# A change to a kernel

A Trainium2 kernel in raw Bass. Each change is traced through the code before it is run; then its result is given, and at the end why.

## The inputs

From the reference program:

~~~python
kernel_name = 'mk_decoder_preln_d1_seqx_r4_ae3bd0'
~~~

The reference program's inputs, by name, type and shape:

~~~text
x: float32 [8, 256, 256]
ctx_1024: float32 [8, 77, 256]
mask_BxSxS2_bk1: bool [8, 256, 77]
L0_attn_W_q: float32 [256, 256]
L0_attn_W_k: float32 [256, 256]
L0_attn_W_v: float32 [256, 256]
L0_attn_W_o: float32 [256, 256]
L0_xattn_W_Q: float32 [256, 1024]
L0_xattn_W_K: float32 [256, 1024]
L0_xattn_W_V: float32 [256, 1024]
L0_xattn_W_O: float32 [1024, 256]
L0_ffn_W_fc: float32 [1024, 256]
L0_ffn_b_fc: float32 [1024]
L0_ffn_A_fc: float32 [16, 256]
L0_ffn_B_fc: float32 [1024, 16]
L0_ffn_W_proj: float32 [256, 1024]
L0_ffn_b_proj: float32 [256]
L0_ffn_A_proj: float32 [16, 1024]
L0_ffn_B_proj: float32 [256, 16]
~~~

## The kernel

This version passes the check below. Parts that the changes do not touch are left out, as marked.

~~~python
from contextlib import ExitStack
import numpy as np
import concourse.bass as bass
from concourse import mybir
P = 128
F32 = mybir.dt.float32
F32R = mybir.dt.float32r
BF16 = mybir.dt.bfloat16
U8 = mybir.dt.uint8
# ... lines 10 to 20 stand in the diff
    NB, T, D = x.shape
    QT = T // P
    KD = D // P
    H = 16
    DH = D // H
    HH = H // 2
# ... lines 27 to 31 left out
    R = Afc.shape[1]
    F = wfcT.shape[1]
    FM = F // P
    PAIR = 2 * S2
    W = 256
    STK = 3 * DH
    SX = STK + 2
    SCALE = float(DH) ** -0.5
    XSCALE = float(DX) ** -0.5
    with ExitStack() as ctx:
        def sb(name, shape, dt=F32):
            return ctx.enter_context(nc.sbuf_tensor(name, shape, dt))
        def sem(name):
            return ctx.enter_context(nc.semaphore(name))
        bank = ctx.enter_context(nc.psum_tensor("banks", [P, 8, 512], F32))
        def halves(b, w=W):
            return bank[:, b, :].rearrange("p (a n) -> p a n", n=w)
        ident = sb("ident", [P, P])
        ident_bf = sb("ident_bf", [P, P], BF16)
        causal_qk = sb("causal_qk", [P, 2, P], BF16)
# ... lines 52 to 57 left out
        KW = (XM - 1) * PAIR + W
        low_shapes = {"wqkv": [P, KD, 3 * D], "wo": [P, KD, D], "wq2": [P, KD, XD], "wo2": [P, XM, D],
                      "wfc": [P, KD, F], "wpj": [P, FM, D], "q2": [P, XM, T], "k2": [P, KW]}
        with ExitStack() as before:
            raws, raws_hi = ({name: before.enter_context(nc.sbuf_tensor(name + part, [P, int(np.prod(shape[1:]))], F32))
                              for name, shape in low_shapes.items()} for part in ("_raw", "_raw_hi"))
# ... lines 64 to 77 left out
        attn = sb("attn", [P, QT, D])
        attn_s = [v[:] for v in pair("attn", [P, KD, T])]
        rc_a = sb("rc_a", [P, QT, H])
        q_stack = sb("q_stack", [P, HH, T], F32R)
        k_stack = sb("k_stack", [P, HH, T], F32R)
        v_aug = sb("v_aug", [P, QT, H, 32])
# ... lines 84 to 90 stand in the diff
        x2 = sb("x2", [P, QT, D])
        st_b = sb("st_b", [P, QT, 6])
        mv_b = sb("mv_b", [P, QT, 2])
        rs_b = sb("rs_b", [P, QT, 1])
        xbT = pair("xbT", [P, KD, T])
        hid = q2
# ... lines 97 to 99 left out
        mask_bf = sb("mask_bf", [P, QT, 2, S2], BF16)
# ... lines 101 to 114 left out
        NS = NB * S2
# ... lines 116 to 129 left out
        wmax = sb("wmax", [P, 2, 2])
# ... lines 131 to 133 left out
        rot_dram = nc.dram_tensor("rot_dram", [2, 2, 2, P, T], F32, kind="Internal").ap()
        v2_dram = nc.dram_tensor("v2_dram", [NS, XD], F32, kind="Internal").ap()
        block = ctx.enter_context(nc.Block())
        trig_ld, const_ld, const_ok, k2_zero = sem("trig_ld"), sem("const_ld"), sem("const_ok"), sem("k2_zero")
        weights = ("qkv", "ctx", "wk", "wv", "wo", "fc", "pj", "wo2", "wq")
        w_ld = [sem(f"{w}_ld") for w in weights]
        w_hi = [sem(f"{w}_hi") for w in weights]
        w_lo = [sem(f"{w}_lo") for w in weights]
        kx_ps, kx_ok, kx_st = sem("kx_ps"), sem("kx_ok"), [sem(f"kx_st{g}") for g in range(2)]
        vx_ps, vx_ok, vx_st = sem("vx_ps"), sem("vx_ok"), sem("vx_st")
# ... lines 144 to 150 stand in the diff
        lna_st, lna_mv, lna_rs, xn_a_ok = sem("lna_st"), sem("lna_mv"), sem("lna_rs"), sem("xn_a_ok")
        xaT_ps, xaT_hi, xaT_lo = sem("xaT_ps"), sem("xaT_hi"), sem("xaT_lo")
        qk_ps, v_ps, v_ok = sem("qk_ps"), sem("v_ps"), sem("v_ok")
        trig, rot_ok, rot_hi, rot_lo = sem("trig"), sem("rot_ok"), sem("rot_hi"), sem("rot_lo")
        rot_st, stack_ld = sem("rot_st"), sem("stack_ld")
        shift_ld = [sem("shift_ld0"), sem("shift_ld1")]
        s_ps, s_max = sem("s_ps"), sem("s_max")
        m_split, mT_ps, mT_ok = sem("m_split"), sem("mT_ps"), sem("mT_ok")
        st_ps, p_ok, pv_ps, causal_ok = sem("st_ps"), sem("p_ok"), sem("pv_ps"), sem("causal_ok")
        u_ok, ut_ps, rca_ok, att_ok = sem("u_ok"), sem("ut_ps"), sem("rca_ok"), sem("att_ok")
        atT_ps, att_hi, att_lo = sem("atT_ps"), sem("att_hi"), sem("att_lo")
        lna_ve, lnb_ve = sem("lna_ve"), sem("lnb_ve")
        o_ps, x1_ok = sem("o_ps"), sem("x1_ok")
        lnb_st, lnb_mv, lnb_rs, xn_b_ok = sem("lnb_st"), sem("lnb_mv"), sem("lnb_rs"), sem("xn_b_ok")
        xbT_ps, xbT_hi, xbT_lo = sem("xbT_ps"), sem("xbT_hi"), sem("xbT_lo")
        mask_ld, mask_ok, k2_ld, v2_ld = sem("mask_ld"), sem("mask_ok"), sem("k2_ld"), sem("v2_ld")
        k2_hi, k2_lo = sem("k2_hi"), sem("k2_lo")
        q2_ps, q2_hi, q2_lo = sem("q2_ps"), sem("q2_hi"), sem("q2_lo")
        s2_ps, mx2_ok, sub_ok, e2_ok = sem("s2_ps"), sem("mx2_ok"), sem("sub_ok"), sem("e2_ok")
        sm2_ok, rc2_ok, nrm_ok = sem("sm2_ok"), sem("rc2_ok"), sem("nrm_ok")
        t2_ps, p2T_ok, c2_ps, c2_hi, c2_lo = (sem(n) for n in ("t2_ps", "p2T_ok", "c2_ps", "c2_hi", "c2_lo"))
        o2_ps, x2_ok, x2b_ok = sem("o2_ps"), sem("x2_ok"), sem("x2b_ok")
        fc_ps, gl_ok, hid_hi, hid_lo = sem("fc_ps"), sem("gl_ok"), sem("hid_hi"), sem("hid_lo")
        y_ps, y_ok, y_st = sem("y_ps"), sem("y_ok"), sem("y_st")
        def score_bank(h):
            return (h if h < 10 else h + 1) % 3
        MAX_BANKS = (1, 2)
        def shifted_bank(a, g):
            if a == 0 or g < 3:
                return 0, 1
            return (5, 2) if g % 2 else (0, 2)
        def elements(first, step, drain):
            def run(eng):
                first()
                for i in range(2, NB - 2):
                    step(i, i - 1, i + 1, i + 2)
                step(NB - 2, NB - 3, NB - 1, None)
                step(NB - 1, NB - 2, None, None)
                drain(NB - 1)
            return run
        STACK_DMAS = 16
        QKV_W, CTX_W, WK_W, WV_W, WO_W, FC_W, PJ_W, WO2_W, WQ_W = range(9)
# ... lines 193 to 196 left out
        def own_keys(v):
            return [v[64 * p:64 * p + DX, 0:XM * PAIR].rearrange("p (m a s) -> p m a s", a=2, s=S2)[:, :, p, :]
# ... lines 199 to 202 left out
        def load_raw(eng, k, *views):
            for dst, src in views:
                eng.dma_start(dst, src).then_inc(w_ld[k], 16)
        def tiles(k, n):
            return raw_of[k].rearrange("p (k n) -> p k n", n=n)
        def rows(w):
            return w.rearrange("(k p) n -> p k n", p=P)
        @block.sync
        def _(sp):
            def first_input():
                sp.dma_start(x_in[:], x[0].rearrange("(q p) d -> p q d", p=P)).then_inc(x_ld, 16)
            def weight(k):
                if k == QKV_W:
                    load_raw(sp, k, *[(tiles(k, 3 * D)[:, :, j * D:(j + 1) * D], rows(w))
                                      for j, w in enumerate((wqT, wkT, wvT))])
                elif k == FC_W:
                    sp.wait_ge(vx_ps, 2 * VT)
                    load_raw(sp, k, (tiles(k, F), rows(wfcT)))
                else:
                    source, n = {CTX_W: (ctxT, NS), WK_W: (wK, XD), WV_W: (wV, XD), WO_W: (woT, D), PJ_W: (wpjT, D),
                                 WO2_W: (wO, D), WQ_W: (wQ, XD)}[k]
                    load_raw(sp, k, (tiles(k, n), rows(source)))
# ... lines 225 to 227 left out
            def biases():
                sp.dma_start(bfc_t[:], bfc).then_inc(const_ld, 16)
                sp.dma_start(bpj_t[:], bpj.broadcast_to([P, D])).then_inc(const_ld, 16)
# ... lines 231 to 240 left out
            def store_rotated(n):
                sp.wait_ge(stack_ld, 16 * STACK_DMAS * n)
                sp.sem_inc(waited_sp, 1)
                for w in range(2):
                    for piece, done in ((0, rot_hi), (1, rot_lo)):
                        sp.wait_ge(done, 2 * n + w + 1)
# ... lines 247 to 249 left out
            def stacks(n, half):
                if half == 0:
                    sp.wait_ge(rot_st, 16 * 4 * (n + 1))
                    sp.sem_inc(waited_sp, 1)
                if not (isinstance(n, int) and n == 0):
                    sp.wait_ge(st_ps, HH * (n - 1) + HH // 2 * (half + 1))
                    sp.sem_inc(waited_sp, 1)
                part = slice(half * HH // 2, (half + 1) * HH // 2)
                for w, (stack, pieces, one) in enumerate(((q_stack, 0, 2 * DH), (k_stack, DH, 0))):
                    rows = rot_dram[w].rearrange("c j (i g p) t -> p (c j i) g t", g=HH, p=2)
                    for p in range(2):
                        at = 64 * p + pieces
                        sp.dma_start(stack[at:at + 2 * DH, part, :].bitcast(F32),
                                     rows[p, :, part]).then_inc(stack_ld, 16)
                        at = 64 * p + one
                        sp.dma_start(stack[at:at + DH, part, :].bitcast(F32),
                                     rows[p, 0:DH, part]).then_inc(stack_ld, 16)
# ... lines 267 to 270 left out
            def shifts(a, half):
                sp.wait_ge(mT_ok, 2 * a + half + 1)
                sp.sem_inc(waited_sp, 1)
                part = slice(half * HH // 2, (half + 1) * HH // 2)
                for p in range(2):
                    sp.dma_start(q_stack[64 * p + STK:64 * p + SX, part, :].bitcast(F32),
                                 mnegT[32 * half + p * HH:32 * half + (p + 1) * HH, :].bitcast(F32)).then_inc(shift_ld[half], 16)
# ... lines 278 to 298 left out
            def first():
# ... lines 300 to 329 left out
                weight(FC_W)
# ... lines 331 to 360 left out
            elements(first, step, drain)(sp)
        @block.gpsimd
        def _(pool):
            pool.memset(ident[:], 0.0)
            pool.memset(causal_qk[:], 0.0).then_inc(const_ok, 1)
# ... lines 366 to 373 stand in the diff
            pool.memset(v_aug[:], 0.0).then_inc(const_ok, 1)
# ... lines 375 to 383 stand in the diff
                pool.memset(lora_b, 0.0).then_inc(up_zero, 1)
                pool.dma_start(lora_a, Apj).then_inc(lora_rows_ld, 16)
                pool.wait_ge(up_zero, 2)
                for group in range(4):
                    pool.dma_start(lora_b[32 * group:32 * group + R, :], BfcT).then_inc(lora_rows_ld, 16)
# ... lines 389 to 392 left out
            def clear_keys():
                pool.wait_ge(vx_ps, 2 * VT)
                for v in k2:
                    last = pool.memset(v[:].bitcast(F32), 0.0)
                last.then_inc(k2_zero, 1)
# ... lines 398 to 401 left out
            def rotate(a, w):
# ... lines 403 to 406 left out
                pool.tensor_tensor(rot[:, w, 1, :], tcos[:, 1, :], tsin[:, 0, :], ALU.add).then_inc(rot_ok, 1)
# ... lines 408 to 416 left out
            def normalise(b, g):
                pool.wait_ge(rc2_ok, 4 * b + g + 1)
                pool.tensor_tensor(sc2[g % 2], sc2[g % 2],
                                   rc2[:, g % 2].rearrange("p g a -> p g a ()").broadcast_to([P, 4, 2, S2]),
                                   ALU.mult).then_inc(nrm_ok, 1)
            def causal(a, g):
                pool.wait_ge(p_ok, HH * a + g + 1)
                pool.sem_inc(waited_pool, 1)
                n = 2 * g % 8
                for h in (n, n + 1):
                    diagonal = probs[:, h, 0:2 * P].rearrange("p (c n) -> p c n", n=P)
                    last = pool.affine_select(out=diagonal, in_=diagonal, compare_op=ALU.is_ge, fill=0.0, base=0,
                                              pattern=[[0, 2], [1, P]], channel_multiplier=-1)
                last.then_inc(causal_ok, 1)
            def residual_bias(b):
# ... lines 432 to 435 left out
                for q in range(QT):
                    last = pool.tensor_tensor(x2b[:, q, :], x2[:, q, :], bpj_t[:], ALU.add)
                last.then_inc(x2b_ok, 1)
            def store_result(b):
                pool.wait_ge(y_ok, b + 1)
                pool.dma_start(out[b].rearrange("(q p) d -> p q d", p=P), y).then_inc(y_st, 16)
            def first():
                inverse_deviation(rs_a, lna_ve, lna_rs, 0)
                rotate(0, 0)
# ... lines 445 to 451 stand in the diff
                causal(0, 1)
                store_values(0)
                causal(0, 2)
                causal(0, 3)
                store_values(1)
# ... lines 457 to 464 left out
                clear_keys()
                inverse_deviation(rs_b, lnb_ve, lnb_rs, 0)
                rotate(2, 0)
                rotate(2, 1)
                normalise(0, 0)
# ... lines 470 to 476 stand in the diff
                causal(1, 2)
                causal(1, 3)
                causal(1, 4)
                inverse_deviation(rs_a, lna_ve, lna_rs, 3)
                causal(1, 5)
# ... lines 482 to 524 left out
        def _(pe):
            def product(dst, w, x_, first, last, **kw):
                pe.matmul(dst, w[0], x_[0], start=first, stop=False, **kw)
                pe.matmul(dst, w[0], x_[1], start=False, stop=False, **kw)
                return pe.matmul(dst, w[1], x_[0], start=False, stop=last, **kw)
            def both(pr, *index):
                return [v[index] for v in pr]
            def keys(m):
# ... lines 533 to 535 left out
                for half in range(2):
                    n = 2 * m + half
                    if n >= 4:
                        pe.wait_ge(kx_ok, n - 3)
                    for k in range(KD):
                        mm = product(bank[:, 3 + n % 4, 0:HS], both(wk2, slice(None), k, slice(m * P, m * P + P)),
                                     both(ctx_s, slice(None), k, slice(half * HS, (half + 1) * HS)),
                                     k == 0, k == KD - 1)
                    mm.then_inc(kx_ps, 1)
            def values2(t):
# ... lines 546 to 548 left out
                rows = min(P, NS - t * P)
                for half in range(2):
                    n = 2 * t + half
                    if n >= 4:
                        pe.wait_ge(vx_ok, n - 3)
                    for k in range(KD):
                        mm = product(bank[0:rows, 3 + n % 4, :], both(ctx_s, slice(None), k, slice(t * P, t * P + rows)),
# ... lines 556 to 563 stand in the diff
                    pe.wait_ge(lora_add, c)
                for j in range(2):
                    m = 2 * c + j
                    mm = pe.matmul(bank[:, 7, j * D:(j + 1) * D], lora_a[:, m * P:(m + 1) * P], x2[0:R, 1, :],
                                   start=True, stop=True)
                mm.then_inc(down_ps, 1)
            def transpose_a(a):
                if isinstance(a, int) and a == 0:
                    pe.wait_ge(const_ok, 7)
# ... lines 573 to 577 left out
                for k in range(KD):
                    for q in range(QT):
                        mm = pe.transpose(bank[:, 1, k * T + q * P:k * T + (q + 1) * P],
                                          xn_a[:, q, k * P:(k + 1) * P], ident[:])
                mm.then_inc(xaT_ps, 1)
            def project(a, w):
# ... lines 584 to 590 left out
                for j in range(2):
                    for k in range(KD):
                        mm = product(halves(2 - w)[:, j, :],
                                     both(wqkv, slice(None), k, slice(w * D + j * P, w * D + (j + 1) * P)),
                                     both(xaT, slice(None), k), k == 0, k == KD - 1)
                mm.then_inc(qk_ps, 1)
            def project_v(a):
                pe.wait_ge(trig, 2 * a + 1)
                for q in range(QT):
                    for k in range(KD):
                        mm = product(halves(2)[:, q, :], both(xaT, slice(None), k, slice(q * P, (q + 1) * P)),
                                     both(wqkv, slice(None), k, slice(2 * D, 3 * D)), k == 0, k == KD - 1)
                mm.then_inc(v_ps, 1)
            def scores(a, g, rotated):
# ... lines 605 to 608 left out
                        pe.wait_ge(xbT_lo, 2 * a - 1)
                elif g == 1:
                    pe.wait_ge(v_ok, a + 1)
                    pe.wait_ge(s_max, H * a + 1)
                else:
                    pe.wait_ge(s_max, H * a + (2 * g if g == 5 else 2 * g - 1))
# ... lines 615 to 632 stand in the diff
                mm.then_inc(mT_ps, 1)
            def shifted(a, g):
                if g % 4 == 0:
                    pe.wait_ge(shift_ld[g // 4], 16 * 2 * (a + 1))
                if g == 0:
                    pe.wait_ge(s_max, H * a + H)
                bk, back = shifted_bank(a, g)
                if g >= back and (a == 0 or g != 3):
                    pe.wait_ge(p_ok, HH * a + g + 1 - back)
                for k in (1, 0):
                    for p in range(2):
                        rows = slice(64 * p, 64 * p + SX)
                        mm = pe.matmul(halves(bk + p)[:, 1 - k, k * P:T], k_stack[rows, g, k * P:(k + 1) * P],
                                       q_stack[rows, g, k * P:T], start=(k == 1), stop=(k == 0), skip_group_check=True)
                mm.then_inc(st_ps, 1)
            def weigh(a, g):
                pe.wait_ge(causal_ok, HH * a + 2 * g + 2)
# ... lines 650 to 654 left out
                dst = halves(2)[:, g % 2, :]
                for j in range(4):
                    pe.matmul(dst[32 * j:32 * j + 32, :], v_aug[:, 0, 4 * g + j, :],
                              probs[:, (4 * g + j) % 8, P:3 * P], start=True, stop=False, skip_group_check=True)
                for j in range(4):
                    mm = pe.matmul(dst[32 * j:32 * j + 32, P:T], v_aug[:, 1, 4 * g + j, :],
                                   probs[:, (4 * g + j) % 8, 0:P], start=False, stop=True, skip_group_check=True)
                mm.then_inc(pv_ps, 1)
            def turn_a(a):
                pe.wait_ge(u_ok, 2 * a + 2)
                for q in range(QT):
                    for g in range(4):
                        mm = pe.transpose(bank[:, q, g * P:(g + 1) * P], unnorm[:, g, q * P:(q + 1) * P], ident[:])
                mm.then_inc(ut_ps, 1)
            def turn_back_a(a):
                pe.wait_ge(att_ok, a + 1)
                for k in range(KD):
                    for q in range(QT):
                        mm = pe.transpose(bank[:, 0, k * T + q * P:k * T + (q + 1) * P],
                                          attn[:, q, k * P:(k + 1) * P], ident[:])
                mm.then_inc(atT_ps, 1)
            def output_a(a):
# ... lines 677 to 680 left out
                for q in range(QT):
                    for k in range(KD):
                        mm = product(halves(0)[:, q, :], both(attn_s, slice(None), k, slice(q * P, (q + 1) * P)),
                                     both(wo, slice(None), k), k == 0, k == KD - 1)
                mm.then_inc(o_ps, 1)
            def transpose_b(b, n):
                pe.wait_ge(xn_b_ok, 2 * b + n + 1)
                for k in range(KD):
                    for q in range(QT):
                        mm = pe.transpose(bank[:, 7 * n, k * T + q * P:k * T + (q + 1) * P],
                                          xn_b[:, q, k * P:(k + 1) * P], ident[:])
                mm.then_inc(xbT_ps, 1)
            def queries(b, g):
# ... lines 694 to 700 left out
                for c in range(2):
                    m = 2 * g + c
                    for k in range(KD):
                        mm = product(halves(3 + g)[:, c, :], both(wq2, slice(None), k, slice(m * P, (m + 1) * P)),
                                     both(xbT, slice(None), k), k == 0, k == KD - 1)
                mm.then_inc(q2_ps, 1)
            def scores2(b, g):
                if g == 0:
                    pe.wait_ge(q2_lo, 4 * b + 2)
                    pe.wait_ge(mask_ok, b + 1)
                    pe.wait_ge(k2_lo, 2 * b + 2)
                else:
                    pe.wait_ge(sub_ok, 4 * b + g)
# ... lines 714 to 722 stand in the diff
                                     skip_group_check=True)
                mm.then_inc(s2_ps, 1)
            def transpose2(b, g):
                pe.wait_ge(nrm_ok, 4 * b + g + 1)
                if g == 0:
                    pe.wait_ge(q2_lo, 4 * b + 4)
                else:
                    pe.wait_ge(c2_lo, 4 * b + g)
                for c in range(2):
                    for p in range(2):
                        for q in range(QT):
                            mm = pe.transpose(bank[0:S2, 5 + c, p * T + q * P:p * T + (q + 1) * P],
                                              sc2[g % 2][:, c * QT + q, p, :], ident[:])
                mm.then_inc(t2_ps, 1)
            def weigh2(b, g):
# ... lines 738 to 740 left out
                for c in range(2):
                    for j in range(4):
                        col = (2 * g + c) * P + 32 * j
                        mm = pe.matmul(halves(5)[32 * j:32 * j + 32, c, :], v2[:, col:col + 32],
                                       p2T[:, 2 * c + j // 2, :], start=True, stop=True, skip_group_check=True)
                mm.then_inc(c2_ps, 1)
            def output2(b, g):
                if g == 0:
# ... lines 749 to 755 stand in the diff
                    m = 2 * g + c
                    for q in range(QT):
                        mm = product(halves(7)[:, q, :], both(c2, slice(None), c, slice(q * P, (q + 1) * P)),
                                     both(wo2, slice(None), m), m == 0 and q == 0, m == XM - 1,
                                     skip_group_check=True)
                mm.then_inc(o2_ps, 1)
            def narrow(b):
# ... lines 763 to 766 left out
                for k in range(KD):
                    for piece in range(2):
                        mm = pe.matmul(bank[:, 7, 0:T], up_a[:, k, :], xbT[piece][:, k, :],
                                       start=(k == 0 and piece == 0), stop=(k == KD - 1 and piece == 1))
                mm.then_inc(up_ps, 1)
            def hidden(b, g):
                if g == 0:
# ... lines 774 to 780 stand in the diff
                    dst = halves(3 + g)[:, c, :]
                    for k in range(KD):
                        for piece in range(2):
                            pe.matmul(dst, wfc[0][:, k, m * P:(m + 1) * P], xbT[piece][:, k, :],
                                      start=(k == 0 and piece == 0), stop=False)
                    mm = pe.matmul(dst, up_b[:, m * P:(m + 1) * P], up_x[:], start=False, stop=True)
                mm.then_inc(fc_ps, 1)
            def project_down(b, g):
# ... lines 789 to 791 left out
                for c in range(2):
                    m = 2 * g + c
                    for q in range(QT):
                        mm = product(halves(7)[:, q, :], both(hid, slice(None), m, slice(q * P, (q + 1) * P)),
                                     both(wpj, slice(None), m), m == 0 and q == 0, m == FM - 1,
                                     skip_group_check=True)
                if g == 3:
                    mm.then_inc(y_ps, 1)
            def first():
                transpose_a(0)
                project(0, 0)
                project(0, 1)
                project_v(0)
                keys(0)
                transpose_a(1)
                keys(1)
                project(1, 0)
# ... lines 809 to 814 stand in the diff
                scores(0, 1, 2)
                scores(0, 2, 2)
                keys(6)
                scores(0, 3, 2)
                scores(0, 4, 2)
                transpose_max(0, 0)
# ... lines 821 to 859 left out
                scores(1, 1, 3)
                scores2(0, 1)
                scores(1, 2, 3)
                transpose2(0, 0)
                lora_down(3)
                scores(1, 3, 3)
# ... lines 866 to 871 stand in the diff
                scores2(0, 3)
                transpose_max(1, 0)
                scores(1, 5, 3)
                transpose2(0, 2)
                output2(0, 1)
                scores(1, 6, 3)
                weigh2(0, 2)
                scores(1, 7, 3)
                transpose2(0, 3)
                output2(0, 2)
                weigh2(0, 3)
                transpose_max(1, 1)
                output2(0, 3)
                shifted(1, 0)
                shifted(1, 1)
                shifted(1, 2)
                shifted(1, 3)
# ... lines 889 to 1029 left out
        def _(act):
            def split_hi(k):
                if k == PJ_W:
                    act.wait_ge(lora_add, 4)
# ... lines 1034 to 1037 left out
            def keys(m):
                for half in range(2):
                    n = 2 * m + half
                    act.wait_ge(kx_ps, n + 1)
                    act.activation(k_slots[m][:, half * HS:(half + 1) * HS], bank[:, 3 + n % 4, 0:HS],
                                   ACT.Copy).then_inc(kx_ok, 1)
            def values2(t):
                rows = min(P, NS - t * P)
                if t == 0:
                    act.wait_ge(kx_st[0], K_STORES[0])
                for half in range(2):
                    n = 2 * t + half
                    act.wait_ge(vx_ps, n + 1)
                    act.activation(v_stage[t][0:rows, half * 512:(half + 1) * 512], bank[0:rows, 3 + n % 4, :],
                                   ACT.Copy).then_inc(vx_ok, 1)
            def copy(dst, src, done):
                act.activation(dst, src, ACT.Copy).then_inc(done, 1)
            def xaT_part(a):
                act.wait_ge(xaT_ps, a + 1)
                act.wait_ge(v_ps, a)
                copy(xaT[0][:].rearrange("p k t -> p (k t)"), bank[:, 1, :], xaT_hi)
# ... lines 1059 to 1067 left out
            def maxima(a, half):
                act.wait_ge(mT_ps, 2 * a + half + 1)
                act.wait_ge(shift_ld[half], 16 * 2 * a)
                copy(mnegT[32 * half:32 * half + H, :], bank[0:H, MAX_BANKS[half], 0:T], mT_ok)
            def exponentials(a, g, rotated):
                act.wait_ge(st_ps, HH * a + g + 1)
# ... lines 1074 to 1079 left out
                bk = shifted_bank(a, g)[0]
                n = 2 * g % 8
                act.activation(probs[:, n:n + 2, :], bank[:, bk:bk + 2, P:4 * P], ACT.Exp,
                               scale=SCALE).then_inc(p_ok, 1)
# ... lines 1084 to 1088 left out
            def attention_hi(a):
                act.wait_ge(atT_ps, a + 1)
                copy(attn_s[0].rearrange("p k t -> p (k t)"), bank[:, 0, :], att_hi)
            def xbT_part(b, n):
                act.wait_ge(xbT_ps, 2 * b + n + 1)
                act.wait_ge(fc_ps if n == 0 else q2_ps, 4 * b + 4 * n)
                copy(xbT[0][:].rearrange("p k t -> p (k t)"), bank[:, 7 * n, :], xbT_hi)
# ... lines 1096 to 1104 left out
            def exponentials2(b, g):
                act.wait_ge(sub_ok, 4 * b + g + 1)
                act.activation(sc2[g % 2], sc2[g % 2], ACT.Exp, scale=XSCALE).then_inc(e2_ok, 1)
            def probabilities2(b, g):
# ... lines 1109 to 1113 left out
                copy(p2T.rearrange("p (c a) t -> p c (a t)", c=2), bank[0:S2, 5:7, :], p2T_ok)
# ... lines 1115 to 1118 left out
            def narrow(b):
                act.wait_ge(up_ps, b + 1)
                act.wait_ge(fc_ps, 4 * b)
                copy(up_x[:], bank[:, 7, 0:T], up_hi)
            def hidden(b, g):
# ... lines 1124 to 1131 left out
                for c in range(2):
                    m = 2 * g + c
                    last = act.activation(gl[:, g % 2, c, :], halves(3 + g)[:, c, :], ACT.Gelu,
                                          scale=wscale[:, 0:1], bias=bfc_t[:, m:m + 1])
                last.then_inc(gl_ok, 1)
# ... lines 1137 to 1306 left out
        def _(dve):
            def split_lo(k):
                dve.wait_ge(w_hi[k], 1)
                dve.tensor_tensor(split_to[k][1], raw_of[k], split_to[k][0].bitcast(F32),
                                  ALU.subtract).then_inc(w_lo[k], 1)
            def largest(n, k):
                dve.wait_ge(w_ld[k], 16)
# ... lines 1314 to 1326 stand in the diff
                    dve.tensor_scalar(w, w, ROUND, QMAX, ALU.subtract, ALU.min).then_inc(wstep[n], 1)
                elif k == FC_W:
                    dve.tensor_scalar(split_to[k][0], w, -QMAX - 1.0, None, ALU.max).then_inc(wstep[n], 1)
                else:
                    dve.tensor_scalar(w, w, -QMAX - 1.0, wscale[:, n:n + 1], ALU.max, ALU.mult).then_inc(wstep[n], 1)
            def up_weights():
                dve.wait_ge(up_zero, 1)
                dve.wait_ge(lora_ld, 16 * 2)
                for group in range(4):
                    last = dve.tensor_copy(up_a[:, :, 32 * group:32 * group + R], up_raw[:])
                last.then_inc(up_a_ok, 1)
# ... lines 1338 to 1344 stand in the diff
                dve.tensor_copy(up_b, lora_b).then_inc(up_b_ok, 1)
                dve.wait_ge(up_b_ok, 2)
                low(up_b[64:96, :], lora_b[64:96, :], up_b[64:96, :], up_b_ok)
            def narrow_lo(b):
                dve.wait_ge(up_hi, b + 1)
# ... lines 1350 to 1356 stand in the diff
            def statistics(src, st, mv, rs, sems, ve_ok, n):
                st_ok, mv_ok, rs_ok, xn_ok = sems
                for q in range(QT):
                    last = dve.bn_stats(st[:, q, :], src[:, q, :])
                last.then_inc(st_ok, 1)
                dve.wait_ge(st_ok, n + 1)
                dve.sem_inc(waited_dve, 1)
                for q in range(QT):
                    last = dve.bn_aggr(mv[:, q, :], st[:, q, :])
                last.then_inc(mv_ok, 1)
                dve.wait_ge(mv_ok, n + 1)
                dve.tensor_scalar(rs[:], mv[:, :, 1:2], EPS, None, ALU.add).then_inc(ve_ok, 1)
            def norm(src, xn, mv, rs, sems, n):
                st_ok, mv_ok, rs_ok, xn_ok = sems
                dve.wait_ge(rs_ok, n + 1)
                for q in range(QT):
                    last = dve.tensor_scalar(xn[:, q, :], src[:, q, :], mv[:, q, 0:1], rs[:, q, :],
                                             ALU.subtract, ALU.mult)
                last.then_inc(xn_ok, 1)
            def low(dst, src, hi, done):
                dve.tensor_tensor(dst, src, hi.bitcast(F32), ALU.subtract).then_inc(done, 1)
# ... lines 1378 to 1385 left out
            def xaT_part(a):
                dve.wait_ge(xaT_hi, a + 1)
                low(xaT[1][:].rearrange("p k t -> p (k t)"), bank[:, 1, :],
                    xaT[0][:].rearrange("p k t -> p (k t)"), xaT_lo)
            def rotary(a, w):
# ... lines 1391 to 1400 left out
                for dst, table in ((tcos, cos_t), (tsin, sin_t)):
                    last = dve.tensor_tensor(dst, halves(2 - w),
                                             table[:].rearrange("p t -> p () t").broadcast_to([P, 2, T]), ALU.mult)
                last.then_inc(trig, 1)
            def maxima(a, h):
# ... lines 1406 to 1426 stand in the diff
                dve.reciprocal(rc_a[:], u[:, :, :, DH]).then_inc(rca_ok, 1)
                dve.wait_ge(rca_ok, a + 1)
                for q in range(QT):
                    last = dve.tensor_tensor(attn[:, q, :].rearrange("p (h d) -> p h d", h=H), u[:, q, :, 0:DH],
                                             rc_a[:, q].rearrange("p h -> p h ()").broadcast_to([P, H, DH]), ALU.mult)
                last.then_inc(att_ok, 1)
            def attention_lo(a):
                dve.wait_ge(att_hi, a + 1)
                low(attn_s[1].rearrange("p k t -> p (k t)"), bank[:, 0, :],
                    attn_s[0].rearrange("p k t -> p (k t)"), att_lo)
            def residual_a(a):
# ... lines 1438 to 1440 left out
                dve.tensor_tensor(x1[:], halves(0), x_res[:], ALU.add).then_inc(x1_ok, 1)
            def context_keys(b):
                for p, (lo, raw, hi) in enumerate(zip(own_keys(k2[1]), own_keys(raws["k2"]), own_keys(k2[0]))):
                    dve.wait_ge(k2_hi, 2 * b + p + 1)
                    low(lo, raw, hi, k2_lo)
            def mask_bias(b):
                dve.wait_ge(mask_ld, 16 * (b + 1))
                dve.wait_ge(s2_ps, 4 * b)
                for q in range(QT):
                    last = dve.tensor_scalar(mask_bf[:, q], mask_u8[:, q:q + 1, :].broadcast_to([P, 2, S2]),
                                             NEG, None, ALU.mult)
                last.then_inc(mask_ok, 1)
# ... lines 1453 to 1460 left out
            def xbT_part(b, n):
                dve.wait_ge(xbT_hi, 2 * b + n + 1)
                low(xbT[1][:].rearrange("p k t -> p (k t)"), bank[:, 7 * n, :],
                    xbT[0][:].rearrange("p k t -> p (k t)"), xbT_lo)
            def queries(b, g):
                dve.wait_ge(q2_hi, 4 * b + g + 1)
                low(q2[1][:, 2 * g:2 * g + 2], halves(3 + g), q2[0][:, 2 * g:2 * g + 2], q2_lo)
            def softmax2(b, g):
                r = g % 2
                dve.wait_ge(s2_ps, 4 * b + g + 1)
                ps = bank[:, 3:5, :].rearrange("p c (q n) -> p (c q) n", q=2)[:, :, 0:PAIR] \
                    .rearrange("p g (a s) -> p g a s", a=2)
                dve.tensor_reduce(mx2[:, r], ps, AX_X, ALU.max).then_inc(mx2_ok, 1)
# ... lines 1474 to 1478 left out
                dve.tensor_tensor(sc2[r], ps, mx2[:, r].rearrange("p g a -> p g a ()").broadcast_to([P, 4, 2, S2]),
                                  ALU.subtract).then_inc(sub_ok, 1)
            def sums2(b, g):
                r = g % 2
                dve.wait_ge(e2_ok, 4 * b + g + 1)
                dve.tensor_reduce(sm2[:, r], sc2[r], AX_X, ALU.add).then_inc(sm2_ok, 1)
                dve.wait_ge(sm2_ok, 4 * b + g + 1)
                dve.reciprocal(rc2[:, r], sm2[:, r]).then_inc(rc2_ok, 1)
            def context_lo(b, g):
                dve.wait_ge(c2_hi, 4 * b + g + 1)
                low(c2[1][:], halves(5), c2[0][:], c2_lo)
            def residual_b(b):
                dve.wait_ge(o2_ps, 4 * b + 4)
                dve.wait_ge(x2b_ok, b)
                dve.tensor_tensor(x2[:], halves(7), x1[:], ALU.add).then_inc(x2_ok, 1)
            def hidden_lo(b, g):
                dve.wait_ge(hid_hi, 4 * b + g + 1)
                low(hid[1][:, 2 * g:2 * g + 2], gl[:, g % 2], hid[0][:, 2 * g:2 * g + 2], hid_lo)
            def result(b):
# ... lines 1498 to 1500 left out
                dve.tensor_tensor(y, halves(7), x2b, ALU.add).then_inc(y_ok, 1)
            def first():
# ... lines 1503 to 1514 left out
                largest(1, PJ_W)
# ... lines 1516 to 1527 left out
                scale(1, PJ_W)
# ... lines 1529 to 1552 left out
                norm_b(0, 0)
                rotary(2, 0)
                xbT_part(0, 0)
                context_keys(0)
                mask_bias(0)
                queries(0, 0)
# ... lines 1559 to 1564 stand in the diff
                queries(0, 2)
                maxima(1, 2)
                sums2(0, 0)
                queries(0, 3)
                maxima(1, 3)
                softmax2(0, 1)
                maxima(1, 4)
                maxima(1, 5)
# ... lines 1573 to 1578 stand in the diff
                split_max(1, 0)
# ... lines 1580 to 1586 stand in the diff
                maxima(1, 10)
                maxima(1, 11)
                sums2(0, 3)
                maxima(1, 12)
                maxima(1, 13)
                context_lo(0, 2)
                maxima(1, 14)
# ... lines 1594 to 1600 stand in the diff
                norm_b(0, 1)
                quantise(0, FC_W, 1)
                xbT_part(0, 1)
                quantise(0, FC_W, 2)
                up_rows()
                context_keys(1)
# ... lines 1607 to 1728 left out
def rotary_tables(tokens, head_width, repeat):
    half = head_width // 2
    theta = np.float32(10000.0) ** (np.float32(-2.0) * np.arange(half, dtype=np.float32) / np.float32(head_width))
    angles = np.arange(tokens, dtype=np.float32)[None, :] * theta.astype(np.float32)[:, None]
    rows = [np.repeat(f(angles).astype(np.float32), repeat, axis=0) for f in (np.cos, np.sin)]
    return rows
def kernel(x, ctx_1024, mask_BxSxS2_bk1, L0_attn_W_q, L0_attn_W_k, L0_attn_W_v, L0_attn_W_o, L0_xattn_W_Q,
# ... lines 1736 to 1739 left out
    H = 16
# ... lines 1741 to 1768 left out
~~~

## The check

Each version is built for the chip and then run in the instruction-level simulator with its race detector on. The run must end, and the outputs must be finite and agree with the reference within bounds. A version can fail by a data race, a semaphore race, a deadlock, NaN or inf, wrong values, a read of memory that it has not written, or a refusal by the build. The simulator fills memory that was never written with NaN and refuses most reads of bytes that still belong to an earlier tile.

## Change 1, to the kernel above

~~~diff
--- before.py
+++ after.py
@@ -10,11 +10,11 @@
 ALU = mybir.AluOpType
 ACT = mybir.ActivationFunctionType
 AX_X = mybir.AxisListType.X
-RMAX = bass.bass_isa.ReduceOp.max
 EPS = 1e-5
 QMAX = 127.0
 ROUND = 12582912.0
 NEG = -float(2.0 ** 100)
+HUGE = 3.0e38
 LORA_SCALE = 2.0
 def decoder_layer(nc, x, ctxT, mask, wqT, wkT, wvT, woT, wQ, wK, wV, wO, wfcT, bfc, Afc, BfcT,
                   wpjT, bpj, Apj, BpjT, cos, sin, out):
@@ -84,7 +84,7 @@
         probs = sb("probs", [P, 8, 3 * P])
         tcos = probs[:, 0:4, :].rearrange("p a b -> p (a b)")[:, 0:2 * T].rearrange("p (j t) -> p j t", j=2)
         tsin = probs[:, 4:8, :].rearrange("p a b -> p (a b)")[:, 0:2 * T].rearrange("p (j t) -> p j t", j=2)
-        mneg = sb("mneg", [P, 3, 2, HH])
+        mneg = sb("mneg", [P, 2, 2, HH])
         mneg_s = sb("mneg_s", [P, 2, QT, 2, 2, HH // 2], F32R)
         mnegT = sb("mnegT", [64, T], F32R)
         x1 = sb("x1", [P, QT, D])
@@ -144,7 +144,7 @@
         lora_ld, lora_rows_ld, down_ps, lora_add = sem("lora_ld"), sem("lora_rows_ld"), sem("down_ps"), sem("lora_add")
         up_zero, up_a_ok, up_b_ok = sem("up_zero"), sem("up_a_ok"), sem("up_b_ok")
         up_ps, up_hi, up_lo = sem("up_ps"), sem("up_hi"), sem("up_lo")
-        wmax_ok, wmax_all = [sem("fc_max"), sem("pj_max")], [sem("fc_max_all"), sem("pj_max_all")]
+        wmax_ok, wmax_ps = [sem("fc_max"), sem("pj_max")], [sem("fc_max_ps"), sem("pj_max_ps")]
         wstep = [sem("fc_step"), sem("pj_step")]
         waited_sp, waited_dve, waited_pool = sem("waited_sp"), sem("waited_dve"), sem("waited_pool")
         x_ld, xres_ld = sem("x_ld"), sem("xres_ld")
@@ -366,8 +366,8 @@
             pool.wait_ge(const_ok, 1)
             pool.affine_select(out=ident[:], in_=ident[:], compare_op=ALU.not_equal, fill=1.0, base=0,
                                pattern=[[-1, P]], channel_multiplier=1).then_inc(const_ok, 1)
-            pool.affine_select(out=causal_qk[:], in_=causal_qk[:], compare_op=ALU.is_ge, fill=NEG, base=0,
-                               pattern=[[0, 2], [-1, P]], channel_multiplier=1).then_inc(const_ok, 1)
+            pool.affine_select(out=causal_qk[:, 1], in_=causal_qk[:, 1], compare_op=ALU.is_ge, fill=NEG, base=0,
+                               pattern=[[-1, P]], channel_multiplier=1).then_inc(const_ok, 1)
             pool.wait_ge(const_ok, 2)
             pool.tensor_copy(ident_bf[:], ident[:]).then_inc(const_ok, 1)
             pool.memset(half_a[:], -0.5)
@@ -375,9 +375,6 @@
             pool.wait_ge(const_ok, 5)
             pool.memset(v_aug[:, :, :, DH:DH + 1], 1.0).then_inc(const_ok, 1)
             pool.memset(k_stack[:].bitcast(F32), 1.0).then_inc(const_ok, 1)
-            def quantiser(n):
-                pool.wait_ge(wmax_ok[n], 1)
-                pool.partition_all_reduce(wmax[:, n, 1:2], wmax[:, n, 0:1], P, RMAX).then_inc(wmax_all[n], 1)
             def lora_rows():
                 pool.wait_ge(kx_st[1], K_STORES[1])
                 pool.memset(up_a[:].bitcast(F32), 0.0).then_inc(up_zero, 1)
@@ -445,7 +442,6 @@
                 rotate(0, 1)
                 inverse_deviation(rs_a, lna_ve, lna_rs, 1)
                 rotate(1, 0)
-                quantiser(1)
                 rotate(1, 1)
                 lora_rows()
                 causal(0, 0)
@@ -470,7 +466,6 @@
                 normalise(0, 1)
                 normalise(0, 2)
                 normalise(0, 3)
-                quantiser(0)
                 inverse_deviation(rs_b, lnb_ve, lnb_rs, 1)
                 causal(1, 0)
                 causal(1, 1)
@@ -556,8 +551,16 @@
                                      both(wfc, slice(None), k, slice(half * 512, (half + 1) * 512)),
                                      k == 0, k == KD - 1)
                     mm.then_inc(vx_ps, 1)
+            def spread_largest(n):
+                pe.wait_ge(wmax_ok[n], 1)
+                if n == 1:
+                    pe.wait_ge(const_ok, 7)
+                else:
+                    pe.wait_ge(lora_add, 4)
+                pe.transpose(bank[:, 7, 0:P], wmax[:, n, 0:1].broadcast_to([P, P]), ident[:]).then_inc(wmax_ps[n], 1)
             def lora_down(c):
                 if c == 0:
+                    pe.wait_ge(wstep[1], 1)
                     pe.wait_ge(lora_ld, 16 * 2)
                     pe.wait_ge(lora_rows_ld, 16 * 5)
                 else:
@@ -615,18 +618,15 @@
                 if g == 6:
                     pe.wait_ge(mT_ok, 2 * a + 1)
                 banks = (score_bank(2 * g), score_bank(2 * g + 1))
-                for bk in banks:
-                    pe.matmul(bank[:, bk, P:3 * P], ident_bf[:], causal_qk[:].rearrange("p a n -> p (a n)"),
-                              start=True, stop=False, skip_group_check=True)
                 for q in (1, 0):
                     for p in range(2):
                         rows = slice(64 * p, 64 * p + STK)
                         keys_q = (q + 1) * P
                         mm = pe.matmul(halves(banks[p])[:, 1 - q, 0:keys_q], q_stack[rows, g, q * P:(q + 1) * P],
-                                       k_stack[rows, g, 0:keys_q], start=False, stop=(q == 0), skip_group_check=True)
+                                       k_stack[rows, g, 0:keys_q], start=(q == 1), stop=(q == 0), skip_group_check=True)
                 mm.then_inc(s_ps, 1)
             def transpose_max(a, half):
-                pe.wait_ge(m_split, 6 * a + 3 * half + 3)
+                pe.wait_ge(m_split, 4 * a + 2 * half + 2)
                 for q in range(QT):
                     mm = pe.transpose(bank[0:H, MAX_BANKS[half], q * P:(q + 1) * P],
                                       mneg_s[:, half, 1 - q].rearrange("p a c h -> p (a c h)").bitcast(F32), ident[:])
@@ -714,9 +714,8 @@
                 for c in range(2):
                     m = 2 * g + c
                     dst = halves(3 + c)
-                    for q in range(QT):
-                        pe.matmul(dst[:, q, 0:PAIR], ident_bf[:], mask_bf[:, q].rearrange("p a s -> p (a s)"),
-                                  start=(q == 0), stop=False, skip_group_check=True)
+                    pe.matmul(dst[:, :, 0:PAIR], ident_bf[:], mask_bf[:].rearrange("p q a s -> p q (a s)"),
+                              start=True, stop=False, skip_group_check=True)
                     for q in range(QT):
                         mm = product(dst[:, q, :], both(q2, slice(None), m, slice(q * P, (q + 1) * P)),
                                      both(k2, slice(None), slice(m * PAIR, m * PAIR + W)), False, q == QT - 1,
@@ -749,7 +748,7 @@
                     pe.wait_ge(y_ok, b)
                     if isinstance(b, int) and b == 0:
                         pe.wait_ge(w_lo[WO2_W], 1)
-                        pe.wait_ge(lora_add, 4)
+                        pe.wait_ge(wstep[0], 1)
                 pe.wait_ge(c2_hi, 4 * b + g + 1)
                 pe.wait_ge(c2_lo, 4 * b + g + 1)
                 for c in range(2):
@@ -774,7 +773,7 @@
                     pe.wait_ge(c2_lo, 4 * b + 4)
                     pe.wait_ge(up_lo, b + 1)
                     if isinstance(b, int) and b == 0:
-                        pe.wait_ge(wstep[0], 5)
+                        pe.wait_ge(wstep[0], 6)
                         pe.wait_ge(up_b_ok, 3)
                 for c in range(2):
                     m = 2 * g + c
@@ -809,6 +808,7 @@
                 keys(2)
                 keys(3)
                 project(1, 1)
+                spread_largest(1)
                 keys(4)
                 scores(0, 0, 2)
                 keys(5)
@@ -866,6 +866,7 @@
                 weigh2(0, 0)
                 scores2(0, 2)
                 scores(1, 4, 3)
+                spread_largest(0)
                 transpose2(0, 1)
                 output2(0, 0)
                 weigh2(0, 1)
@@ -1314,13 +1315,15 @@
                 dve.tensor_reduce(wmax[:, n, 0:1], raw_of[k], AX_X, ALU.max,
                                   apply_absolute_value=True).then_inc(wmax_ok[n], 1)
             def scale(n, k):
-                dve.wait_ge(wmax_all[n], 1)
+                dve.wait_ge(wmax_ps[n], 1)
+                dve.tensor_reduce(wmax[:, n, 1:2], bank[:, 7, 0:P], AX_X, ALU.max).then_inc(wstep[n], 1)
+                dve.wait_ge(wstep[n], 1)
                 dve.tensor_scalar(wscale[:, n:n + 1], wmax[:, n, 1:2], 1.0 / QMAX, None, ALU.mult).then_inc(wstep[n], 1)
-                dve.wait_ge(wstep[n], 1)
+                dve.wait_ge(wstep[n], 2)
                 dve.reciprocal(winv[:, n:n + 1], wscale[:, n:n + 1]).then_inc(wstep[n], 1)
             def quantise(n, k, part):
                 w = raw_of[k]
-                dve.wait_ge(wstep[n], 2 + part)
+                dve.wait_ge(wstep[n], 3 + part)
                 if part == 0:
                     dve.tensor_scalar(w, w, winv[:, n:n + 1], ROUND, ALU.mult, ALU.add).then_inc(wstep[n], 1)
                 elif part == 1:
@@ -1338,7 +1341,7 @@
                 dve.wait_ge(up_a_ok, 1)
                 low(up_a[:, :, 96:96 + R], up_raw[:], up_a[:, :, 96:96 + R], up_a_ok)
             def up_rows():
-                dve.wait_ge(wstep[0], 5)
+                dve.wait_ge(wstep[0], 6)
                 dve.wait_ge(lora_rows_ld, 16 * 5)
                 dve.tensor_scalar(lora_b, lora_b, winv[:, 0:1], LORA_SCALE, ALU.mult, ALU.mult).then_inc(up_b_ok, 1)
                 dve.wait_ge(up_b_ok, 1)
@@ -1350,7 +1353,7 @@
                 low(up_x[32:64, :], bank[32:64, 7, 0:T], up_x[32:64, :], up_lo)
             def add_lora(n, k, c):
                 w = raw_of[k][:, c * 512:(c + 1) * 512]
-                dve.wait_ge(wstep[n], 5)
+                dve.wait_ge(wstep[n], 6)
                 dve.wait_ge(down_ps, c + 1)
                 dve.scalar_tensor_tensor(out=w, in0=bank[:, 7, :], scalar=LORA_SCALE, in1=w,
                                          op0=ALU.mult, op1=ALU.add).then_inc(lora_add, 1)
@@ -1406,21 +1409,23 @@
                 if h % 2 == 0:
                     dve.wait_ge(s_ps, HH * a + h // 2 + 1)
                 if h == 0:
-                    dve.wait_ge(m_split, 6 * a)
-                dve.tensor_reduce(mneg[:, :, h % 2, h // 2], bank[:, score_bank(h), 0:3 * P].rearrange("p (c n) -> p c n", n=P),
-                                  AX_X, ALU.max, negate=True).then_inc(s_max, 1)
+                    dve.wait_ge(m_split, 4 * a)
+                held = bank[:, score_bank(h), 0:3 * P]
+                for row, (at, bias) in enumerate(((slice(0, 2 * P), causal_qk[:].rearrange("p a n -> p (a n)")),
+                                                  (slice(2 * P, 3 * P), causal_qk[:, 1]))):
+                    last = dve.tensor_tensor_reduce(out=held[:, at], in0=held[:, at], in1=bias, scale=-1.0, scalar=HUGE,
+                                                    op0=ALU.add, op1=ALU.min,
+                                                    accum_out=mneg[:, row, h % 2, h // 2:h // 2 + 1])
+                last.then_inc(s_max, 1)
             def split_max(a, half):
-                done = 6 * a + 3 * half
+                done = 4 * a + 2 * half
                 part = slice(half * HH // 2, (half + 1) * HH // 2)
                 dve.wait_ge(s_max, H * a + HH * (half + 1))
                 if a > 0:
                     dve.wait_ge(mT_ps, 2 * a + half - 1)
-                dve.tensor_tensor(mneg[:, 1, :, part], mneg[:, 0, :, part], mneg[:, 1, :, part],
-                                  ALU.min).then_inc(m_split, 1)
+                dve.tensor_copy(mneg_s[:, half, :, :, 0, :], mneg[:, :, :, part]).then_inc(m_split, 1)
                 dve.wait_ge(m_split, done + 1)
-                dve.tensor_copy(mneg_s[:, half, :, :, 0, :], mneg[:, 1:3, :, part]).then_inc(m_split, 1)
-                dve.wait_ge(m_split, done + 2)
-                low(mneg_s[:, half, :, :, 1, :], mneg[:, 1:3, :, part], mneg_s[:, half, :, :, 0, :], m_split)
+                low(mneg_s[:, half, :, :, 1, :], mneg[:, :, :, part], mneg_s[:, half, :, :, 0, :], m_split)
             def attention(a):
                 dve.wait_ge(ut_ps, a + 1)
                 u = bank[:, 0:QT, :].rearrange("p q (h e) -> p q h e", h=H)
@@ -1559,6 +1564,7 @@
                 queries(0, 1)
                 rotary(2, 1)
                 add_lora(1, PJ_W, 2)
+                largest(0, FC_W)
                 softmax2(0, 0)
                 maxima(1, 0)
                 maxima(1, 1)
@@ -1573,6 +1579,7 @@
                 maxima(1, 6)
                 sums2(0, 1)
                 add_lora(1, PJ_W, 3)
+                scale(0, FC_W)
                 context_lo(0, 0)
                 split_lo(WO2_W)
                 maxima(1, 7)
@@ -1580,7 +1587,6 @@
                 maxima(1, 8)
                 maxima(1, 9)
                 softmax2(0, 2)
-                largest(0, FC_W)
                 sums2(0, 2)
                 context_lo(0, 1)
                 softmax2(0, 3)
@@ -1594,7 +1600,6 @@
                 maxima(1, 15)
                 split_max(1, 1)
                 context_lo(0, 3)
-                scale(0, FC_W)
                 quantise(0, FC_W, 0)
                 residual_b(0)
                 statistics_b(0, 1)
~~~

### Trace

1. The hunks in order.
   - Constants: `RMAX` goes, `HUGE` comes.
   - `mneg` becomes [P,2,2,HH].
   - `wmax_all` becomes `wmax_ps`.
   - GpSimd: the causal select touches plane 1 only. `quantiser` and both of its calls go.
   - PE: new `spread_largest` on bank 7. `lora_down(0)` waits `wstep[1]`. `scores` loses its bias matmul. `transpose_max` counts 4a+2half+2. `scores2` uses one mask matmul. `output2` waits `wstep[0]` 1, and `hidden` waits 6.
   - PE order: `spread_largest(1)` follows `project(1, 1)`, and `spread_largest(0)` follows `scores(1, 4, 3)`.
   - DVE: `scale`, `quantise`, `up_rows` and `add_lora` counts rise by one. `maxima` uses `tensor_tensor_reduce`. `split_max` has two steps. `largest(0)` and `scale(0)` move earlier.

2. Does the bias still reach the right columns? `causal_qk` is memset to 0 and plane 1 gets NEG where key > query. In a score bank, q=1 fills columns 0:256 (keys 0..255) and q=0 fills 256:384 (keys 0..127). Row 0 adds [zeros, causal] to 0:256, and row 1 adds plane 1 to 256:384. Keys 0..127 are all legal for q=1, so the result matches the old layout.

3. Are the written-bits right without the bias matmul? For p=0, `start=(q == 1)` clears the bits of bank `banks[0]` and writes 0:256. The q=0 matmul has start False and lands on 256:384, where the bits are clear, so it overwrites. p=1 does the same in `banks[1]`, which differs: g=0 uses banks 0,1; g=4 uses 2,0; g=5 uses 2,0; g=7 uses 0,1. The Trainium skill's PSUM page states that `first_mm` clears the whole 2 KiB bank on the written quadrants. DVE has since left negated values there, and these are overwritten too. Within one `scores(a, g)` call the two row tiles never share a bank.

4. Is the DVE instruction legal? `in0` and `out` are fp32 PSUM and `in1` is SBUF bf16, so there is only one PSUM input, within the PSUM page's limit. Shapes are [P,256] against [P,256], then [P,128] against [P,128], and `accum_out` is [P,1]. Read as (in0 + in1) * -1 with a running min from 3.0e38, it gives -max. A masked element gives 2^100, far above the negated score of any unmasked key, so it never wins. The Trainium skill does not state whether `scale` applies before or after op0; after the pair operation is the natural reading. This stays a small doubt.

5. Who orders DVE's new PSUM writes against PE? `last.then_inc(s_max, 1)` sits on the second of two instructions on one queue, and ScalarE/VectorE queues are strict FIFO. `scores(a,4)` waits s_max 16a+7. It reuses bank 2 (h=5) and bank 0 (h=6), both finished at count 7. g=5 waits 10 and reuses bank 2 (h=8) and bank 0 (h=9). g=6 (h=12 bank 1, h=13 bank 2) waits 11, which covers h=10 on bank 2, and mT_ok for bank 1. g=7 waits 13: bank 0 (h=11) and bank 1 (h=12, the 13th). Every overwrite is covered. `causal_qk` is complete for DVE through PE's `const_ok` 7 and then `s_ps`.

6. Counts in `split_max`: two increments per half and four per element. a=0 half 0: the copy makes 1, the wait is done+1=1, low makes 2, and `transpose_max` waits 2. a=1 half 1: done=6, values 7 and 8, wait 4+2+2=8. `maxima(a,0)` waits 4a. Shapes: `mneg_s[:, half, :, :, 0, :]` is [P,2,2,4] and `mneg[:, :, :, part]` is [P,2,2,4]. Row 0 is q=1, and the transpose takes index 1-q, so q=1 reads index 0. The old index 1:3 had the same order. The guard `mT_ps, 2 * a + half - 1` still precedes the first write of `mneg_s`, while `s_max` covers both rows of `mneg`.

7. `scores2`: dst[:, :, 0:PAIR] is [P,2,PAIR] and the moving side is [P,2,PAIR], inside one bank. start=True clears the bank; the products then add on 0:PAIR and overwrite the rest of W. Before, q=0 cleared and q=1 did not, so the result is identical.

8. `spread_largest`: stationary [P,P] with step 0 along the free dimension, fp32, ident fp32. The output is out[i,j]=wmax[j] in `bank[:, 7, 0:P]`, all 128 partitions. `tensor_reduce` max along X gives the global maximum in every partition, which is what the all-reduce gave. `wmax_ok[n]` orders the read of wmax.

9. Who holds bank 7? After `spread_largest(1)` comes DVE's read, which raises wstep[1] to 1, and `lora_down(0)` waits for it. After `lora_down(3)`, `add_lora(1, PJ_W, 3)` reads and raises lora_add to 4, and `spread_largest(0)` waits 4. DVE's second reduce raises wstep[0] to 1 and `output2(0,0)` waits for that. The removed lora_add wait there is implied by the spread earlier on the same queue. Between these calls the printed PE list uses banks 0..2, 3..4 and 5..6 only.

10. `wstep` values: reduce 1, multiply 2, reciprocal 3. Quantise waits 3, 4, 5 and leaves 4, 5, 6. `add_lora`, `up_rows` and `hidden` wait 6. The multiply reads wmax[:, n, 1:2] after waiting 1, and the reciprocal waits 2. DVE is the only incrementer.

11. Can the new order deadlock? `scale(0)` needs `spread_largest(0)`, behind `scores(1, 4, 3)`. That needs s_max 23, or `maxima(1,0..6)`, all printed before `scale`. `scores2(0, 2)` needs sub_ok 2 from `softmax2(0,1)`, also before. `transpose2(0,0)` needs `sums2(0,0)` and `queries(0,3)`, both before. `weigh2(0,0)` was already needed by `context_lo(0,0)`, the next DVE item, so its waits cannot sit later. `transpose2(0,1)` needs c2_lo 1 and stands after the spread. There is no cycle here.

12. Is FC loaded in time for the earlier `largest(0, FC_W)`? `weight(FC_W)` waits `vx_ps` and then loads. A cycle would need a call ahead of it on SP that waits for work behind the spread, such as `shifts(1, ...)`, and those lines are left out. It is also unseen which DVE calls stand before `largest(1, PJ_W)`, which PE now awaits before `scores(0,0)`. The old GpSimd order put quantiser(1) after rotate(1,0) and before rotate(1,1). So `scale(1)` fits after rotary(1,0), and nothing printed ties it to `scores(0,0)`.

13. Did the removed GpSimd waits order anything else? `normalise`, `causal` and `rotate` carry their own semaphores (nrm_ok, causal_ok, rot_ok). `lora_rows` waits `kx_st[1]` itself. No printed consumer loses its edge.

14. Weighing: no printed line fails. The riskiest new access is DVE writing score banks in place, closed by the `s_max` waits in `scores` and the start flag on q=1. The remaining doubts are the unseen SP and DVE orders (a deadlock) and the scale order in the reduce. The forecast is a pass.

Verdict before the run: it passes the check (chance of passing: 82 in 100).

### Result

The version passed the check.

## Why change 1 passed

A near version failed with a data race:

~~~text
PsumBankConflict: PSUM bank conflict (core 0): DVE READ(banks) and the earlier PE WRITE(banks) both use PSUM bank 1, partitions 0-31, and nothing orders them: the earlier instruction is PE instruction #612 and engine DVE is only synchronized with PE instructions through #611.
Prior Instruction I-1871 :  PE Matmult wait:S[fc_max]>=1 out=[dt.float32@banks_set+896:[[4096, 128], [1, 128]]] in=[dt.float32@ident_set:[[128, 128], [1, 128]], dt.float32@wmax_set:[[4, 128], [0, 128]]] start_tensor_calc=True stop_tensor_calc=True is_transpose=True tile_size=(128, 128) tile_position=(0, 0)  update:S[fc_max_ps]++1
[cut]
~~~

From that version to this one (the hunks that bear on the fault; one other is left out):

~~~diff
--- before.py
+++ after.py
@@ -180,6 +180,4 @@
                 return 0, 1
             return (5, 2) if g % 2 else (0, 2)
-        def largest_of(n):
-            return bank[:, 7, 0:P] if n == 1 else bank[:, 1, 3 * P:4 * P]
         def elements(first, step, drain):
             def run(eng):
@@ -558,5 +556,7 @@
                 if n == 1:
                     pe.wait_ge(const_ok, 7)
-                pe.transpose(largest_of(n), wmax[:, n, 0:1].broadcast_to([P, P]), ident[:]).then_inc(wmax_ps[n], 1)
+                else:
+                    pe.wait_ge(lora_add, 4)
+                pe.transpose(bank[:, 7, 0:P], wmax[:, n, 0:1].broadcast_to([P, P]), ident[:]).then_inc(wmax_ps[n], 1)
             def lora_down(c):
                 if c == 0:
@@ -751,5 +749,5 @@
                     if isinstance(b, int) and b == 0:
                         pe.wait_ge(w_lo[WO2_W], 1)
-                        pe.wait_ge(lora_add, 4)
+                        pe.wait_ge(wstep[0], 1)
                 pe.wait_ge(c2_hi, 4 * b + g + 1)
                 pe.wait_ge(c2_lo, 4 * b + g + 1)
@@ -869,4 +867,5 @@
                 scores2(0, 2)
                 scores(1, 4, 3)
+                spread_largest(0)
                 transpose2(0, 1)
                 output2(0, 0)
@@ -880,5 +879,4 @@
                 weigh2(0, 2)
                 scores(1, 7, 3)
-                spread_largest(0)
                 transpose2(0, 3)
                 output2(0, 2)
@@ -1319,5 +1317,5 @@
             def scale(n, k):
                 dve.wait_ge(wmax_ps[n], 1)
-                dve.tensor_reduce(wmax[:, n, 1:2], largest_of(n), AX_X, ALU.max).then_inc(wstep[n], 1)
+                dve.tensor_reduce(wmax[:, n, 1:2], bank[:, 7, 0:P], AX_X, ALU.max).then_inc(wstep[n], 1)
                 dve.wait_ge(wstep[n], 1)
                 dve.tensor_scalar(wscale[:, n:n + 1], wmax[:, n, 1:2], 1.0 / QMAX, None, ALU.mult).then_inc(wstep[n], 1)
@@ -1567,4 +1565,5 @@
                 rotary(2, 1)
                 add_lora(1, PJ_W, 2)
+                largest(0, FC_W)
                 softmax2(0, 0)
                 maxima(1, 0)
@@ -1581,4 +1580,5 @@
                 sums2(0, 1)
                 add_lora(1, PJ_W, 3)
+                scale(0, FC_W)
                 context_lo(0, 0)
                 split_lo(WO2_W)
@@ -1588,5 +1588,4 @@
                 maxima(1, 9)
                 softmax2(0, 2)
-                largest(0, FC_W)
                 sums2(0, 2)
                 context_lo(0, 1)
@@ -1602,5 +1601,4 @@
                 split_max(1, 1)
                 context_lo(0, 3)
-                scale(0, FC_W)
                 quantise(0, FC_W, 0)
                 residual_b(0)
~~~

The fragile place is the PSUM bank that receives `spread_largest(0)`. The near version used `bank[:, 1, 3 * P:4 * P]`, right after `scores(1, 7, 3)`. The message's offset 896 = 512 + 384 is that slice. `score_bank(15)` is 1, so `maxima(1, 15)` reads columns 0:384 of the same bank. The transpose, PE #612, waited only for `fc_max`, while DVE was synchronized through #611, likely the last matmul of `scores(1, 7, 3)`. The printed part of the message names no DVE instruction; that it is `maxima(1, 15)` is likely. Disjoint columns do not help. The rule comes from the message and from the Trainium skill's PSUM page, which has two engines collide by bank and quadrant.

Here the result goes to bank 7. `pe.wait_ge(lora_add, 4)` holds the transpose until `add_lora(1, PJ_W, 3)` has read that bank. `scale(0, FC_W)` waits `wmax_ps[0]` before its reduce, and `pe.wait_ge(wstep[0], 1)` in `output2` keeps the next bank-7 write behind that reduce. Moving `largest` and `scale` earlier on DVE lets PE meet these waits without a cycle.

Score banks, which DVE now also writes in place, stay ordered by the `s_max` waits. `start=(q == 1)` clears the bits before each pair of writes.

The trace in hindsight. The forecast was right. Step 9 decided it: `lora_add` 4 before the transpose and `wstep[0]` 1 after the reduce bracket bank 7. Step 5 recounts correctly: waits 7, 10, 11 and 13, with `mT_ok` for bank 1 at g=6, cover the score banks reused by g=4 to g=7; the waits 1, 3 and 5 of g=1 to g=3, which the step does not list, cover the earlier ones. Step 12 rested on left-out SP and DVE lines and guessed that `scale(1)` fits; step 4 guessed the order of `scale` and op0. The pass settles both doubts for the simulator: no deadlock, and values within bounds. Behaviour on a chip was not run.

To carry over. When a scratch result moves into a PSUM bank, list every other engine's access to that whole bank, unused columns included. Find the wait before the write and the wait that holds the bank's next writer behind the read.
